# A change to a kernel

A Trainium2 kernel in Tile. Each change is traced through the code before it is run; then its result is given, and at the end why.

## The inputs

The reference program's inputs, by name, type and shape:

~~~text
x: float32 [4, 64, 256, 256]
L0_conv_c1_w: float32 [64, 64, 3, 3]
L0_conv_c1_b: float32 [64]
L0_conv_c2_w: float32 [128, 64]
L0_conv_c2_b: float32 [128]
L0_conv_sh_w: float32 [64, 1, 1, 3]
L0_conv_sh_b: float32 [64]
L0_conv_sv_w: float32 [64, 1, 3, 1]
L0_conv_sv_b: float32 [64]
L0_conv_gate_w: float32 [3, 64]
L0_conv_e0_w1: float32 [2, 64]
L0_conv_e0_b1: float32 [2]
L0_conv_e0_w2: float32 [2, 64]
L0_conv_e0_b2: float32 [2]
L0_conv_e0_w3: float32 [64, 2]
L0_conv_e0_b3: float32 [64]
L0_conv_e1_w1: float32 [4, 64]
L0_conv_e1_b1: float32 [4]
L0_conv_e1_w2: float32 [4, 64]
L0_conv_e1_b2: float32 [4]
L0_conv_e1_w3: float32 [64, 4]
L0_conv_e1_b3: float32 [64]
L0_conv_e2_w1: float32 [8, 64]
L0_conv_e2_b1: float32 [8]
L0_conv_e2_w2: float32 [8, 64]
L0_conv_e2_b2: float32 [8]
L0_conv_e2_w3: float32 [64, 8]
L0_conv_e2_b3: float32 [64]
L0_conv_proj_w: float32 [64, 64]
L0_conv_proj_b: float32 [64]
L1_conv_w1: float32 [64, 64, 3, 3]
L1_conv_b1: float32 [64]
L1_conv_gamma1: float32 [64]
L1_conv_beta1: float32 [64]
L1_conv_w2: float32 [64, 64, 3, 3]
L1_conv_b2: float32 [64]
L1_conv_gamma2: float32 [64]
L1_conv_beta2: float32 [64]
~~~

## The kernel

This version passes the check below.

~~~python
from collections import defaultdict
from contextlib import ExitStack
from itertools import zip_longest
import concourse.bass as bass
import concourse.tile as tile
from concourse import bass_isa, mybir
from concourse._compat import with_exitstack
F32 = mybir.dt.float32
F32R = mybir.dt.float32r
AF = mybir.ActivationFunctionType
ALU = mybir.AluOpType
AX = mybir.AxisListType
PSUM = bass.MemoryType.PSUM
DRAM = bass.MemoryType.DRAM
B, C, H, W = 4, 64, 256, 256
P = 128
NPAIR = H // 2
NSKEW = NPAIR + 1
PW = W + 2
GP = 2
GF = GP * W
NG = NPAIR // GP
NOCT = NG // 2
CG = 4
CPAIR = CG * GP
NCH = NG // CG
LOWS = (2, 4, 8)
NLOW = sum(LOWS)
GN_EPS = 1e-5
BN_EPS = 1e-5
KEEP = 14
QMAX = 127.0
ROUND = 12582912.0
@with_exitstack
def conv_preact_kernel(ctx: ExitStack, tc: tile.TileContext, io, col128, colset, col64):
    nc = tc.nc
    x_s = io["x"].rearrange("b c (two r) w -> b (c two) (r w)", two=2)
    out_v = io["out"].rearrange("b c (r two) w -> b two c r w", two=2)
    const = ctx.enter_context(tc.tile_pool(name="const", bufs=1))
    stat = ctx.enter_context(tc.tile_pool(name="stat", bufs=2))
    ring = ctx.enter_context(tc.tile_pool(name="ring", bufs=3))
    psum = ctx.enter_context(tc.tile_pool(name="psum", bufs=1, space=PSUM))
    dram = ctx.enter_context(tc.tile_pool(name="dram", bufs=1, space=DRAM))
    BANKS = {"c": 2, "a": 2, "p": 1, "k": 1, "o": 2}
    def bank(tag, name):
        return psum.tile([P, GP, W], F32, tag=tag, name=name, bufs=BANKS[tag])
    t1_d = [dram.tile([P, NPAIR, W], F32, name=f"t1_d{b}") for b in range(B)]
    y_d = [dram.tile([P, NPAIR, W], F32, name=f"y_d{b}") for b in range(B)]
    y_v = [t.rearrange("(slot c) (q half) w -> half slot c q w", slot=2, half=2) for t in y_d]
    h1_d = [dram.tile([P, NSKEW, W], F32, name=f"h1_d{b}") for b in range(B)]
    h2_d = [dram.tile([P, NPAIR, W], F32, name=f"h2_d{b}") for b in range(B)]
    def flat(t):
        return t.rearrange("p a b -> p (a b)")
    def chunk_in(name):
        return ring.tile([P, CPAIR + 2, PW], F32, tag="in", name=name)
    def dense_in(name, n):
        return flat(chunk_in(name))[:, 0 : n * W].rearrange("p (a b) -> p a b", b=W)
    layers = ExitStack()
    def split_tiles(pool, name):
        tiles = [
            [pool.tile([P, CPAIR + 1, PW], F32R, name=f"half_{name}{i}{j}", bufs=1) for j in range(2)]
            for i in range(2)
        ]
        for t in (*tiles[0], *tiles[1]):
            nc.gpsimd.memset(t.bitcast(F32)[:, :, 0 : PW : PW - 1], 0.0)
        return tiles
    halves = split_tiles(layers.enter_context(tc.tile_pool(name="halves1", bufs=1)), "1")
    work = layers.enter_context(tc.tile_pool(name="work", bufs=2))
    def chunk_out(name, tag, bufs):
        return work.tile([P, CPAIR, W], F32, tag=tag, name=name, bufs=bufs)
    low = work.tile([P, NG // 4, GF], F32, name="low", bufs=1)
    plan = defaultdict(list)
    def at(step, order, call, *args):
        plan[step, order].append((call, args))
    eps = const.tile([P, 1], F32, name="eps")
    nc.vector.memset(eps, GN_EPS)
    eps_bn = const.tile([P, 1], F32, name="eps_bn")
    nc.vector.memset(eps_bn, BN_EPS)
    ones = const.tile([P, P], F32, name="ones")
    nc.vector.memset(ones, 1.0)
    zeros = const.tile([P, PW], F32, name="zeros")
    nc.vector.memset(zeros, 0.0)
    m128 = const.tile([P, io["m128"].shape[1]], F32, name="m128")
    def c128(name):
        return m128[:, col128[name][0] : col128[name][1]]
    def conv_weights(w):
        return w.rearrange("p (k m o) -> p k m o", k=3, m=2)
    def column(name, n=1):
        return const.tile([P, n], F32, name=name)
    av = const.tile([P, 3, C], F32, name="av")
    sv_sum, sh_sum, sh_bias, tap_bias = (column(n) for n in ("sv_sum", "sh_sum", "sh_bias", "tap_bias"))
    end, ends = column("end", 2), column("ends", 2)
    outer = const.tile([P, W], F32, name="outer")
    wk = const.tile([P, 2, 2, 32], F32, name="wk")
    both = const.tile([P, P], F32, name="both")
    k_bias = column("k_bias")
    pw3 = const.tile([P, C], F32, name="pw3")
    pb3 = column("pb3", 3)
    wq = {n: const.tile([P, 6 * P], F32R, name=f"{n}_q") for n in ("w1", "w2")}
    w_scale = {n: column(f"scale_{n}") for n in ("w1", "w2")}
    sh = c128("sh")
    def weights():
        mset_t = chunk_out("mset", "o", 3)
        mset = flat(mset_t)[:, 0 : io["mset"].shape[1]]
        nc.sync.dma_start(mset, io["mset"])
        m64_t = chunk_out("m64", "o", 3)
        m64 = flat(m64_t)[0:C, 0 : io["m64"].shape[1]]
        nc.sync.dma_start(m64, io["m64"])
        def cset(name):
            return mset[:, colset[name][0] : colset[name][1]]
        def c64(name):
            return m64[:, col64[name][0] : col64[name][1]]
        nc.vector.tensor_tensor(flat(av), cset("c2_a"), cset("sv"), ALU.mult)
        nc.vector.tensor_reduce(sv_sum, c128("sv"), AX.X, ALU.add)
        nc.vector.tensor_reduce(sh_sum, sh, AX.X, ALU.add)
        nc.vector.tensor_scalar(sh_bias, sh_sum, c128("c2_ba"), c128("sh_b"), ALU.mult, ALU.add)
        nc.vector.tensor_scalar(tap_bias, sv_sum, sh_bias, c128("sv_b"), ALU.mult, ALU.add)
        for i in range(2):
            nc.vector.tensor_scalar(end[:, i : i + 1], sh[:, 2 * i : 2 * i + 1], c128("c2_ba"), None, ALU.mult)
        nc.vector.tensor_scalar(ends, end, sv_sum, None, ALU.mult)
        nc.vector.tensor_scalar(outer, zeros[:, 0:W], sh_bias, None, ALU.add)
        nc.vector.tensor_tensor(outer[:, 0 : W : W - 1], outer[:, 0 : W : W - 1], end, ALU.subtract)
        nc.vector.tensor_scalar(outer, outer, c128("sv_outer"), None, ALU.mult)
        nc.vector.memset(wk, 0.0)
        ps = bank("k", "ps_wk")
        nc.tensor.matmul(ps[:, 0, 0:NLOW], c64("c2_k"), c64("w2_t")[:, 0:NLOW], start=True, stop=True)
        for s in range(2):
            half = slice(s * C, s * C + C)
            for i in range(2):
                nc.vector.tensor_copy(wk[half, s, i, 16 * i : 16 * i + NLOW], ps[half, 0, 0:NLOW])
        nc.vector.memset(both, 0.0)
        ps = bank("p", "ps_kb")
        nc.tensor.matmul(ps[:, 0, 0:1], c64("w2_t"), c64("c2_bk"), start=True, stop=True)
        nc.vector.tensor_tensor(k_bias, ps[:, 0, 0:1], c128("e_b2"), ALU.add)
        ps = bank("o", "ps_pw3")
        nc.tensor.matmul(ps[:, 0, 0:C], c64("w3"), c64("proj_t")[:, 0:C], start=True, stop=True)
        nc.vector.tensor_copy(pw3, ps[:, 0, 0:C])
        ps = bank("o", "ps_pb3")
        nc.tensor.matmul(ps[:, 0, 0:3], c64("proj_t"), c64("b3"), start=True, stop=True)
        nc.vector.tensor_copy(pb3, ps[:, 0, 0:3])
        for name in ("w1", "w2"):
            w = cset(name)
            top = stat.tile([P, 1], F32, tag="s1", name=f"top_{name}")
            nc.vector.tensor_reduce(top, w, AX.X, ALU.max, apply_absolute_value=True)
            top_all = stat.tile([P, 1], F32, tag="s2", name=f"top_all_{name}")
            nc.gpsimd.partition_all_reduce(top_all, top, P, bass_isa.ReduceOp.max)
            scale = w_scale[name]
            nc.vector.tensor_scalar(scale, top_all, 1.0 / QMAX, None, ALU.mult)
            inv = stat.tile([P, 1], F32, tag="s3", name=f"inv_{name}")
            nc.vector.reciprocal(inv, scale)
            nc.vector.tensor_scalar(w, w, inv, ROUND, ALU.mult, ALU.add)
            nc.vector.tensor_scalar(w, w, ROUND, None, ALU.subtract)
            nc.vector.tensor_scalar(wq[name], w, QMAX, -QMAX, ALU.min, ALU.max)
    def combine(mv, n, avg, eps_t, out, name):
        mean = out[:, 0:1]
        ps = bank("k", f"ps_m_{name}")
        nc.tensor.matmul(ps[:, 0, 0:n], avg, mv[:, :, 0], start=True, stop=True)
        nc.vector.tensor_reduce(mean, ps[:, 0, 0:n], AX.X, ALU.add)
        nc.vector.tensor_scalar(mean, mean, 1.0 / n, None, ALU.mult)
        d = stat.tile([P, n], F32, tag="cd", name=f"d_{name}")
        nc.vector.tensor_scalar(d, mv[:, :, 0], mean, None, ALU.subtract)
        nc.vector.tensor_tensor(d, d, d, ALU.mult)
        nc.vector.tensor_tensor(d, d, mv[:, :, 1], ALU.add)
        ps = bank("p", f"ps_v_{name}")
        nc.tensor.matmul(ps[:, 0, 0:n], avg, d, start=True, stop=True)
        var = stat.tile([P, 1], F32, tag="cv", name=f"var_{name}")
        nc.vector.tensor_reduce(var, ps[:, 0, 0:n], AX.X, ALU.add)
        nc.scalar.activation(var, var, AF.Sqrt, bias=eps_t, scale=1.0 / n)
        nc.vector.reciprocal(out[:, 1:2], var)
    def group_norm(st, avg, out, name):
        mv = stat.tile([P, 1, 2], F32, tag="mv", name=f"mv_{name}")
        nc.vector.bn_aggr(mv[:, 0, :], flat(st))
        combine(mv, 1, avg, eps, out, name)
    def convolve(ps, w, tiles, i, n, matrices=(0, 1)):
        w = conv_weights(w)
        terms = [(kx, m, t) for m in matrices for kx in range(3) for t in tiles]
        for j, (kx, m, t) in enumerate(terms):
            nc.tensor.matmul(
                ps[:, 0:n, :],
                w[:, kx, m, :],
                t[:, i + m : i + m + n, kx : kx + W],
                start=(j == 0),
                stop=(j == len(terms) - 1),
            )
    def prepare(halves, y, k, a=0, e=CPAIR + 1):
        upper, lower = (t[:, a:e, 1 : 1 + W] for t in halves[k % 2])
        nc.scalar.activation(upper, y[:, a:e, :], AF.Copy)
        nc.vector.tensor_tensor(lower, y[:, a:e, :], upper.bitcast(F32), ALU.subtract)
    gn1, gn2, c1s, c1_bias = {}, {}, {}, {}
    bn1 = const.tile([P, B, 2], F32, name="bn1")
    bn2 = const.tile([P, B, 2], F32, name="bn2")
    st_x, x_in = {}, {}
    def stats_load(b, k, tag, bufs):
        x_in[b, k] = chunk_out(f"xs_in_{b}_{k}", tag, bufs)
        nc.sync.dma_start(flat(x_in[b, k]), x_s[b][:, k * CPAIR * W : (k + 1) * CPAIR * W])
    def stats_group(b, g):
        if g == 0:
            st_x[b] = stat.tile([P, NG, 6], F32, tag="st_x", name=f"st_x{b}")
        t = x_in[b, g // CG]
        i = g % CG * GP
        nc.vector.bn_stats(st_x[b][:, g, :], t[:, i : i + GP, :])
    def stats_end(b):
        own = stat.tile([P, 2], F32, tag="gx", name=f"gx_{b}")
        group_norm(st_x.pop(b), c128("avgx"), own, f"x{b}")
        gn1[b] = stat.tile([P, 2], F32, tag="gn1", name=f"gn1_{b}")
        ps = bank("k", f"ps_gx_{b}")
        nc.tensor.matmul(ps[:, 0, 0:2], c128("from_x"), own, start=True, stop=True)
        nc.vector.tensor_copy(gn1[b], ps[:, 0, 0:2])
        c1s[b] = stat.tile([P, 3, 3, C], F32, tag="c1s", name=f"c1s_{b}")
        nc.vector.tensor_scalar(
            c1s[b].rearrange("p a b c -> p (a b c)"), c128("c1"), gn1[b][:, 1:2], None, ALU.mult
        )
        for half in (slice(0, C), slice(C, P)):
            nc.vector.tensor_reduce(both[half, half], c1s[b][half].rearrange("p a b c -> p c (a b)"), AX.X, ALU.add)
        ps = bank("p", f"ps_cb_{b}")
        nc.tensor.matmul(ps[:, 0, 0:1], both, gn1[b][:, 0:1], start=True, stop=True)
        c1_bias[b] = stat.tile([P, 1], F32, tag="c1b", name=f"c1b_{b}")
        nc.vector.tensor_tensor(c1_bias[b], c128("c1_b"), ps[:, 0, 0:1], ALU.subtract)
    xs_of, hs, xss, k_sb, pooled, open_c, open_a = {}, {}, {}, {}, {}, {}, {}
    queued = mybir.DependencyInfo(mybir.DependencyClass.NoSync, mybir.DependencyReason.DATA)
    finished = mybir.DependencyInfo(mybir.DependencyClass.Sync, mybir.DependencyReason.DATA)
    tick = column("tick")
    phase, between, done = [], [], []
    def depend(ins, others, how):
        for i in others:
            tc.add_manual_dep(ins.ins, i.ins.name, how, reason="bank change")
    def divide(ins):
        if phase:
            last = phase.pop()
            depend(last, phase, queued)
            phase.clear()
            depend(ins, [last], queued)
            done[:] = [nc.gpsimd.memset(tick, 0.0)]
            depend(done[0], [last], finished)
        between[:] = [ins]
    def quarter(ps, out_half, in_half, w, rhs, at_out, **flags):
        o, i = (slice(h * C, h * C + C) for h in (out_half, in_half))
        ins = nc.tensor.matmul(ps[o, at_out[0] : at_out[1], :], w[i], rhs[i], **flags)
        if phase:
            depend(ins, phase[:1], queued)
        else:
            depend(ins, between, queued)
            depend(ins, done, finished)
        phase.append(ins)
    def rounds(*lists):
        for calls in zip_longest(*lists):
            for call in calls:
                if call:
                    quarter(*call[0], **call[1])
    def front_load(b, k):
        x = xs_of[b, k] = chunk_in(f"x_{b}_{k}")
        for half, slot, first in ((0, 1, 0), (0, 2, 1), (1, 0, -1), (1, 1, 2)):
            row, last = 2 * k * CPAIR + first, min(2 * (k + 1) * CPAIR, H - 1)
            if row < 0:
                row, slot = row + 4, slot + 2
            n = (last - row) // 4 + 1
            if slot == 0 or (half, slot) == (0, 1) or n > CG:
                n = min(n, CG + 1)
            else:
                n = min(n, CG)
            nc.sync.dma_start(
                x[half * C : half * C + C, slot : slot + 2 * n - 1 : 2, 1 : 1 + W],
                io["x"][b][:, row : row + 4 * n - 3 : 4, :],
            )
    def front_pad(b, k):
        x, mean = xs_of[b, k], gn1[b][:, 0:1]
        edges = zeros[:, 0 : 2 * CPAIR + 4].rearrange("p (a b) -> p a b", b=2)
        nc.gpsimd.tensor_scalar(x[:, :, 0 : PW : PW - 1], edges, mean, None, ALU.add)
        if k == 0:
            nc.gpsimd.tensor_scalar(x[C:P, 0, :], zeros[C:P], mean[C:P], None, ALU.add)
        if k == NCH - 1:
            nc.gpsimd.tensor_scalar(x[0:C, CPAIR + 1, :], zeros[0:C], mean[0:C], None, ALU.add)
    def conv_tile(b, n, t, in_half, first, last):
        ps, x = open_c[n, t], xs_of[b, n // 2]
        base = 4 * (n % 2) + 1
        if in_half == t:
            terms = ([(1, base), (2, base + 1)], [(0, base), (1, base + 1)])
        elif t == 0:
            terms = ([(0, base - 1)], [(2, base)])
        else:
            terms = ([(0, base + 1)], [(2, base + 2)])
        lists = []
        for out_half in range(2):
            calls = [(ky, kx, slot) for ky, slot in terms[out_half] for kx in range(3)]
            lists.append(
                [
                    (
                        (ps, out_half, in_half, c1s[b][:, ky, kx, :], x[:, slot : slot + 3 : 2, kx : kx + W], (0, GP)),
                        dict(start=(first and i == 0), stop=(last and i == len(calls) - 1)),
                    )
                    for i, (ky, kx, slot) in enumerate(calls)
                ]
            )
        return lists
    def front_conv_a(b, n):
        if n == 0:
            pooled[b] = stat.tile([P, NG], F32, tag="pooled", name=f"pooled_{b}")
        for t in range(2):
            open_c[n, t] = bank("c", f"ps_c_{b}_{n}_{t}")
        rounds(*conv_tile(b, n, 0, 0, True, False), *conv_tile(b, n, 1, 1, True, False))
    def front_conv_b(b, n):
        rounds(*conv_tile(b, n, 1, 0, False, True), *conv_tile(b, n, 0, 1, False, True))
        for t in range(2):
            h = hs[b, n, t] = work.tile([P, GP, W], F32, tag=f"h{t}", name=f"h_{b}_{n}_{t}", bufs=5)
            nc.scalar.activation(flat(h), flat(open_c.pop((n, t))), AF.Gelu, bias=c1_bias[b])
    def taps_lists(b, n, slot, in_half, first, last):
        ps = open_a[n, slot]
        own = [(hs[b, n, t], (0, GP), 0) for t in range(2)]
        above = [(hs[b, n - 1, 1], (0, 1), 1)] if n > 0 else []
        above += [(hs[b, n, 1], (1, 2), 0)]
        below = [(hs[b, n, 0], (0, 1), 1)]
        below += [(hs[b, n + 1, 0], (1, 2), 0)] if n < NOCT - 1 else []
        terms = {
            (0, 0): ([(1, [own[0]])], [(1, [own[1]])]),
            (0, 1): ([(2, [own[0]]), (0, above)], [(0, [own[0]]), (2, [own[1]])]),
            (1, 0): ([(0, [own[0]]), (2, [own[1]])], [(0, [own[1]]), (2, below)]),
            (1, 1): ([(1, [own[0]])], [(1, [own[1]])]),
        }[slot, in_half]
        lists = []
        for out_half in range(2):
            calls = [(tap, *piece) for tap, pieces in terms[out_half] for piece in pieces]
            lists.append(
                [
                    (
                        (ps, out_half, in_half, av[:, tap, :], h[:, q : q + to[1] - to[0], :], to),
                        dict(start=(first and i == 0), stop=(last and i == len(calls) - 1)),
                    )
                    for i, (tap, h, to, q) in enumerate(calls)
                ]
            )
        return lists
    def front_taps_a(b, n):
        for slot in range(2):
            open_a[n, slot] = bank("a", f"ps_a_{b}_{n}_{slot}")
        rounds(*taps_lists(b, n, 1, 0, True, False), *taps_lists(b, n, 0, 1, True, False))
    def front_taps_b(b, n):
        rounds(*taps_lists(b, n, 0, 0, False, True), *taps_lists(b, n, 1, 1, False, True))
        for slot in range(2):
            ps = open_a.pop((n, slot))
            t = work.tile([P, GP, W], F32, tag="t", name=f"t_{b}_{n}_{slot}")
            nc.scalar.activation(flat(t), flat(ps), AF.Identity, bias=tap_bias, scale=sh[:, 1:2])
            nc.vector.scalar_tensor_tensor(
                t[:, :, 1:W], ps[:, :, 0 : W - 1], sh[:, 0:1], t[:, :, 1:W], ALU.mult, ALU.add
            )
            nc.vector.scalar_tensor_tensor(
                t[:, :, 0 : W - 1], ps[:, :, 1:W], sh[:, 2:3], t[:, :, 0 : W - 1], ALU.mult, ALU.add
            )
            nc.vector.tensor_tensor(
                t[:, :, 0 : W : W - 1],
                t[:, :, 0 : W : W - 1],
                ends.unsqueeze(1).to_broadcast([P, GP, 2]),
                ALU.subtract,
            )
            if n == 0 and slot == 0:
                nc.vector.tensor_tensor(t[0:C, 0, :], t[0:C, 0, :], outer[0:C], ALU.subtract)
            if n == NOCT - 1 and slot == 1:
                nc.vector.tensor_tensor(t[C:P, 1, :], t[C:P, 1, :], outer[C:P], ALU.subtract)
            g = 2 * n + slot
            xss[b, g] = work.tile([P, GF], F32, tag="xs", name=f"xs_{b}_{g}", bufs=6)
            nc.scalar.activation(xss[b, g], flat(t), AF.Gelu, accum_out=pooled[b][:, g : g + 1])
    def front_k(b, j):
        ps = bank("k", f"ps_k_{b}_{j}")
        for t in range(2):
            for q in range(4):
                nc.tensor.matmul(
                    flat(ps)[32 * q : 32 * q + 32],
                    wk[:, q % 2, t, :],
                    flat(hs[b, 2 * j + q // 2, t]),
                    start=(t == 0),
                    stop=(t == 1),
                )
        k_sb[b, j] = work.tile([P, GF], F32, tag="k", name=f"k_{b}_{j}")
        nc.scalar.activation(k_sb[b, j], flat(ps), AF.Identity, bias=k_bias)
    def front_proj(b, n, slot):
        g = 2 * n + slot
        ps = bank("p", f"ps_p_{b}_{g}")
        divide(nc.tensor.matmul(flat(ps), c128("proj"), xss[b, g], start=True, stop=True))
        k, i = n // 2, 4 * (n % 2) + 1 + slot
        t1 = xs_of[b, k][:, i : i + 3 : 2, 1 : 1 + W]
        nc.vector.tensor_tensor(t1, ps, t1, ALU.add)
        if g % CG == CG - 1:
            nc.sync.dma_start(t1_d[b][:, k * CPAIR : (k + 1) * CPAIR, :], xs_of[b, k][:, 1 : CPAIR + 1, 1 : 1 + W])
    def front_divide(b, n):
        ps = bank("p", f"ps_n_{b}_{n}")
        divide(nc.tensor.matmul(ps[:, 0, 0:1], ones, ones[:, 0:1], start=True, stop=True))
    def front_q(b, j):
        ps = bank("k", f"ps_q_{b}_{j}")
        for q in range(4):
            nc.tensor.matmul(
                flat(ps)[32 * q : 32 * q + 32], c128("e_w1"), xss.pop((b, 4 * j + q)), start=True, stop=True
            )
        nc.vector.scalar_tensor_tensor(low[:, j, :], flat(ps), c128("e_b1"), k_sb.pop((b, j)), ALU.add, ALU.mult)
    wm, out_bias, ys, st_y = {}, {}, {}, {}
    def gate(b):
        psum_t = stat.tile([P, 1], F32, tag="s1", name=f"psum_{b}")
        nc.vector.tensor_reduce(psum_t, pooled.pop(b), AX.X, ALU.add)
        spread = stat.tile([P, P], F32, tag="spread", name=f"spread_{b}", bufs=1)
        nc.vector.tensor_scalar(spread, ones, psum_t, 1.0 / (H * W), ALU.mult, ALU.mult)
        ps = bank("o", f"ps_g_{b}")
        nc.tensor.matmul(ps[:, 0, 0:3], spread, c128("gate"), start=True, stop=True)
        lg = stat.tile([P, 3], F32, tag="lg", name=f"lg_{b}")
        nc.vector.tensor_copy(lg, ps[:, 0, 0:3])
        mx = stat.tile([P, 1], F32, tag="s2", name=f"mx_{b}")
        nc.vector.tensor_reduce(mx, lg, AX.X, ALU.max)
        nc.vector.tensor_scalar(lg, lg, mx, None, ALU.subtract)
        g = stat.tile([P, 3], F32, tag="gate", name=f"gate_{b}")
        nc.scalar.activation(g, lg, AF.Exp)
        tot = stat.tile([P, 1], F32, tag="s3", name=f"tot_{b}")
        nc.vector.tensor_reduce(tot, g, AX.X, ALU.add)
        nc.vector.reciprocal(tot, tot)
        nc.vector.tensor_scalar(g, g, tot, None, ALU.mult)
        keep = stat.tile([P, 3], F32, tag="keep", name=f"keep_{b}")
        beat = stat.tile([P, 2], F32, tag="beat", name=f"beat_{b}")
        for e in range(3):
            for n, o in enumerate(j for j in range(3) if j != e):
                nc.vector.tensor_tensor(
                    beat[:, n : n + 1], g[:, o : o + 1], g[:, e : e + 1], ALU.is_ge if o < e else ALU.is_gt
                )
            nc.vector.tensor_tensor(keep[:, e : e + 1], beat[:, 0:1], beat[:, 1:2], ALU.mult)
        nc.vector.tensor_scalar(keep, keep, -1.0, 1.0, ALU.mult, ALU.add)
        nc.vector.tensor_tensor(g, g, keep, ALU.mult)
        wm[b] = stat.tile([P, 2, C], F32, tag="wm", name=f"wm_{b}")
        for par in range(2):
            pick = stat.tile([P, 3], F32, tag="pick", name=f"pick_{b}_{par}")
            nc.vector.tensor_tensor(pick, g, c128(f"of_{par}"), ALU.mult)
            row = stat.tile([P, 1], F32, tag="row", name=f"row_{b}_{par}")
            nc.vector.tensor_reduce(row, pick, AX.X, ALU.add)
            nc.vector.tensor_scalar(wm[b][:, par, :], pw3, row, None, ALU.mult)
        pick = stat.tile([P, 3], F32, tag="pick", name=f"pick_{b}_b")
        nc.vector.tensor_tensor(pick, g, pb3, ALU.mult)
        out_bias[b] = stat.tile([P, 1], F32, tag="ob", name=f"ob_{b}")
        nc.vector.tensor_reduce(out_bias[b], pick, AX.X, ALU.add)
        nc.vector.tensor_tensor(out_bias[b], out_bias[b], c128("proj_b"), ALU.add)
    def out_load(b, k):
        ys[b, k] = chunk_out(f"y_{b}_{k}", "o", 3)
        nc.sync.dma_start(ys[b, k], t1_d[b][:, k * CPAIR : (k + 1) * CPAIR, :])
    def out_groups(b, j):
        if j == 0:
            st_y[b] = stat.tile([P, NG, 6], F32, tag="st_y", name=f"st_y{b}", bufs=1)
        pss = []
        for g in (2 * j, 2 * j + 1):
            q = slice(32 * (g % 4), 32 * (g % 4) + 32)
            ps = bank("o", f"ps_o_{b}_{g}")
            nc.tensor.matmul(flat(ps), flat(wm[b])[q], low[q, g // 4, :], start=True, stop=True)
            pss.append(ps)
        for g, ps in zip((2 * j, 2 * j + 1), pss):
            k, i = g // CG, g % CG // 2 * 4 + g % 2
            y = ys[b, k][:, i : i + 3 : 2, :]
            nc.vector.scalar_tensor_tensor(y, ps, out_bias[b], y, ALU.add, ALU.add)
            nc.vector.bn_stats(st_y[b][:, g, :], y)
            if g % CG == CG - 1:
                y = ys.pop((b, k))
                for half in range(2):
                    for slot in range(2):
                        nc.sync.dma_start(
                            y_v[b][half, slot][:, k * CG : (k + 1) * CG],
                            y[half * C : half * C + C, slot : CPAIR - 1 + slot : 2],
                        )
    def out_end(b):
        gn2[b] = const.tile([P, 3], F32, name=f"gn2_{b}")
        group_norm(st_y.pop(b), c128("avg4"), gn2[b][:, 0:2], f"y{b}")
        nc.vector.tensor_scalar(gn2[b][:, 2:3], gn2[b][:, 0:1], gn2[b][:, 1:2], -1.0, ALU.mult, ALU.mult)
    y_in, h_out, st_h = {}, {}, {}
    def conv1_load(b, k):
        y = y_in[b, k] = dense_in(f"yn_{b}_{k}", CPAIR + 1)
        a = 1 if k == 0 else 0
        nc.sync.dma_start(y[:, a : CPAIR + 1, :], y_d[b][:, k * CPAIR + a - 1 : (k + 1) * CPAIR, :])
    def conv1_prepare(b, k):
        y = y_in.pop((b, k))
        a = 1 if k == 0 else 0
        if k == 0:
            nc.gpsimd.memset(y[:, 0, :], 0.0)
        nc.scalar.activation(y[:, a:, :], y[:, a:, :], AF.Identity, bias=gn2[b][:, 2:3], scale=gn2[b][:, 1:2])
        prepare(halves, y, k)
    def conv1(b, s):
        if s == 0:
            st_h[b] = stat.tile([P, NG + 1, 6], F32, tag="st_h", name=f"st_h{b}")
        k, i = s // CG, s % CG * GP
        st = st_h[b]
        ps = bank("ca"[s % 2], f"ps_h_{b}_{s}")
        if s < NG:
            if i == 0:
                h_out[b] = chunk_out(f"h1_{b}_{k}", "s", 2)
            h = h_out[b][:, i : i + GP, :]
            convolve(ps, wq["w1"], halves[k % 2], i, GP)
            nc.scalar.activation(h, ps, AF.Identity, bias=c128("b1"), scale=w_scale["w1"])
            if s == 0:
                nc.vector.bn_stats(st[0:C, NG, :], h[0:C, 0, :])
                nc.vector.bn_stats(st[:, 0, :], h[:, 1, :])
            else:
                nc.vector.bn_stats(st[:, s, :], h)
            if s % CG == CG - 1:
                nc.scalar.dma_start(h1_d[b][:, k * CPAIR : (k + 1) * CPAIR, :], h_out.pop(b))
        else:
            h = stat.tile([P, 1, W], F32, tag="h_end", name=f"h_end_{b}")
            convolve(ps, wq["w1"], halves[(NCH - 1) % 2], CPAIR, 1, (0,))
            nc.scalar.activation(h, ps[:, 0:1, :], AF.Identity, bias=c128("b1"), scale=w_scale["w1"])
            nc.vector.bn_stats(st[C:P, NG, :], h[C:P, 0, :])
            nc.scalar.dma_start(h1_d[b][:, NPAIR:NSKEW, :], h)
            nc.vector.bn_aggr(bn1[:, b, :], flat(st_h.pop(b)))
    for k in range(NCH):
        stats_load(0, k, *(("s", 2), ("o", 3))[k % 2])
        if k == 0:
            nc.sync.dma_start(m128, io["m128"])
        for g in range(k * CG, (k + 1) * CG):
            stats_group(0, g)
    for k in range(2):
        front_load(0, k)
    weights()
    stats_end(0)
    for k in range(2):
        front_pad(0, k)
    F_STEPS = NOCT
    CONV1 = B * F_STEPS
    def plan_front(b):
        t = b * F_STEPS
        for k in range(NCH):
            if b > 0 or k >= 2:
                at(t + 2 * k - 1, 0, front_load, b, k)
                at(t + 2 * k - 1, 1, front_pad, b, k)
        for n in range(NOCT):
            at(t + n, 2, front_conv_a, b, n)
            at(t + n, 5, front_conv_b, b, n)
            at(t + n + 2, 6, front_taps_a, b, n)
            at(t + n + 2, 9, front_taps_b, b, n)
            at(t + n + 3, 3, front_proj, b, n, 0)
            at(t + n + 3, 7, front_proj, b, n, 1)
        for j in range(NG // 4):
            at(t + 2 * j + 3, 4, front_k, b, j)
            at(t + 2 * j + 4, 8, front_q, b, j)
        if b == 0:
            for n in range(3):
                at(n, 3, front_divide, b, n)
                at(n, 7, front_divide, b, n)
        at(t + NOCT + 2, 1, gate, b)
    def plan_stats(b, t, per):
        for k in range(NCH):
            at(t + int((k - 1) * CG / per), 0, stats_load, b, k, "s", 2)
        for g in range(NG):
            at(t + int(g / per), 10, stats_group, b, g)
        at(t + int(NG / per) + 1, 10, stats_end, b)
    def plan_out(b, t, per, order):
        for k in range(NCH):
            at(t + int((k - 1.5) * 2 / per) - 1, 0, out_load, b, k)
        for j in range(NG // 2):
            at(t + int(j / per), order, out_groups, b, j)
        at(t + int(NG / 2 / per) + 1, 10, out_end, b)
    def plan_conv1(b):
        t = CONV1 + b * (NG + 1)
        for k in range(NCH):
            at(CONV1 - 1 + 2 * k if b == 0 and k < 3 else t + 4 * k - 9, 0, conv1_load, b, k)
            at(t + (-1, 2)[k] if b == 0 and k < 2 else t + 4 * k - 4, 1, conv1_prepare, b, k)
        for s in range(NG + 1):
            at(t + s, 2, conv1, b, s)
    for b in range(B):
        plan_front(b)
        if b < B - 1:
            plan_stats(b + 1, b * F_STEPS + 2, 2.35)
        plan_out(b, (b + 1) * F_STEPS + 3, 1.25 if b < B - 1 else 0.25, 4)
        plan_conv1(b)
    for key in sorted(plan):
        for call, args in plan[key]:
            call(*args)
    def bn_affine(mv, gamma, beta, out, name):
        ms = stat.tile([P, 2], F32, tag="ms", name=f"ms_{name}")
        combine(mv, B, c128("avg2"), eps_bn, ms, name)
        nc.vector.tensor_tensor(out[:, 0:1], ms[:, 1:2], c128(gamma), ALU.mult)
        t = stat.tile([P, 1], F32, tag="s1", name=f"t_{name}")
        nc.vector.tensor_tensor(t, ms[:, 0:1], out[:, 0:1], ALU.mult)
        nc.vector.tensor_tensor(out[:, 1:2], c128(beta), t, ALU.subtract)
    h_in = {}
    chunks = [(b, k) for b in range(B) for k in range(NCH)]
    def conv2_load(i):
        b, k = chunks[i]
        h = h_in[i] = dense_in(f"h_{b}_{k}", CPAIR + 1)
        nc.sync.dma_start(h, h1_d[b][:, k * CPAIR : (k + 1) * CPAIR + 1, :])
    def conv2_prepare(i):
        b, k = chunks[i]
        h = h_in.pop(i)
        cuts = (0, GP + 1, CPAIR + 1) if i == 0 else (0, CPAIR + 1)
        for a, e in zip(cuts, cuts[1:]):
            nc.scalar.activation(h[:, a:e, :], h[:, a:e, :], AF.Relu, bias=ss1[:, 1:2], scale=ss1[:, 0:1])
            if k == 0 and a == 0:
                nc.gpsimd.memset(h[C:P, 0, :], 0.0)
            if k == NCH - 1:
                nc.gpsimd.memset(h[0:C, CPAIR, :], 0.0)
            prepare(halves2, h, k, a, e)
    for i in range(2):
        conv2_load(i)
    ss1 = const.tile([P, 2], F32, name="ss1")
    bn_affine(bn1, "g1", "be1", ss1, "bn1")
    layers.close()
    kept = ctx.enter_context(tc.tile_pool(name="kept", bufs=1, reuse_waits="tile"))
    halves_pool = ExitStack()
    halves2 = split_tiles(
        halves_pool.enter_context(tc.tile_pool(name="halves2", bufs=1, reuse_waits="tile")), "2"
    )
    conv2_prepare(0)
    h2 = {}
    def chunk_h2(b, k):
        h2[b, k] = kept.tile([P, CPAIR, W], F32, tag="h2", name=f"h2_{b}_{k}", bufs=KEEP)
        return h2[b, k]
    for i, (b, k) in enumerate(chunks):
        if k == 0:
            st = stat.tile([P, NG, 6], F32, tag="st_h", name=f"st_h2_{b}")
        h = chunk_h2(b, k)
        for n in range(CG):
            if n == 0 and i + 2 < len(chunks):
                conv2_load(i + 2)
            if n == 0 and i + 1 < len(chunks):
                conv2_prepare(i + 1)
            ps = bank("ca"[n % 2], f"ps_h2_{b}_{k}_{n}")
            convolve(ps, wq["w2"], halves2[k % 2], n * GP, GP)
            o = h[:, n * GP : (n + 1) * GP, :]
            nc.scalar.activation(o, ps, AF.Identity, bias=c128("b2"), scale=w_scale["w2"])
            nc.vector.bn_stats(st[:, k * CG + n, :], o)
        if i < len(chunks) - KEEP:
            nc.scalar.dma_start(h2_d[b][:, k * CPAIR : (k + 1) * CPAIR, :], h)
            del h2[b, k]
        if k == NCH - 1:
            nc.vector.bn_aggr(bn2[:, b, :], flat(st))
    steps = chunks[-KEEP:] + chunks[:-KEEP]
    shift = const.tile([P, B], F32, name="shift")
    ss2 = const.tile([P, 2], F32, name="ss2")
    y_of = {}
    halves_pool.close()
    end = ctx.enter_context(tc.tile_pool(name="end", bufs=2, reuse_waits="tile"))
    AHEAD = 4
    def end_load(i):
        b, k = steps[i]
        if i % 5 < 3:
            y_of[i] = dense_in(f"y_end_{b}_{k}", CPAIR)
        else:
            y_of[i] = end.tile([P, CPAIR, W], F32, tag="y", name=f"y_end_{b}_{k}")
        nc.sync.dma_start(y_of[i], y_d[b][:, k * CPAIR : (k + 1) * CPAIR, :])
    for i in range(AHEAD):
        end_load(i)
    bn_affine(bn2, "g2", "be2", ss2, "bn2")
    for b in range(B):
        nc.vector.tensor_scalar(shift[:, b : b + 1], gn2[b][:, 2:3], ss2[:, 1:2], None, ALU.add)
    for i, (b, k) in enumerate(steps):
        if i + AHEAD < len(steps):
            end_load(i + AHEAD)
        y, h = y_of.pop(i), h2.pop((b, k))
        v = end.tile([P, CPAIR, W], F32, tag="v", name=f"v_{b}_{k}")
        nc.scalar.activation(v, y, AF.Identity, bias=shift[:, b : b + 1], scale=gn2[b][:, 1:2])
        nc.vector.scalar_tensor_tensor(h, h, ss2[:, 0:1], v, ALU.mult, ALU.add)
        nc.vector.scalar_tensor_tensor(h, h, 0.0, y, ALU.max, ALU.add)
        for par in range(2):
            nc.sync.dma_start(out_v[b, par][:, k * CPAIR : (k + 1) * CPAIR, :], h[par * C : (par + 1) * C])
        j = i - 3 + KEEP
        if i >= 3 and j < len(steps):
            b2, k2 = steps[j]
            nc.sync.dma_start(chunk_h2(b2, k2), h2_d[b2][:, k2 * CPAIR : (k2 + 1) * CPAIR, :])
def _packed(parts, rows):
    import numpy as np
    at, cols, n = {}, [], 0
    for name, a in parts.items():
        a = np.asarray(a).reshape(rows, -1)
        at[name] = (n, n + a.shape[1])
        cols.append(a)
        n += a.shape[1]
    return np.ascontiguousarray(np.concatenate(cols, axis=1)), at
def _layout(a):
    import numpy as np
    f = np.float32
    def pair(t, taps):
        z = np.zeros_like(t[..., 0, :])
        return np.concatenate(
            [np.stack([z if k is None else t[..., k, :] for k in outs], -2) for outs in taps]
        )
    N = None
    TO_SKEWED = (((N, 0), (0, 1)), ((1, 2), (2, N)))
    TO_ALIGNED = (((1, 0), (0, N)), ((N, 2), (2, 1)))
    def conv(w, how):
        t = w.transpose(1, 3, 2, 0)
        return np.stack([pair(t, taps) for taps in how], 2)
    def twice(v):
        return np.concatenate([v, v])
    def diagonal(m):
        z = np.zeros_like(m)
        return np.concatenate([np.concatenate([m, z], 1), np.concatenate([z, m], 1)])
    def rank_rows(v):
        v = np.concatenate([v, np.zeros((16 - NLOW, v.shape[1]), f)])
        return np.tile(v, (8, 1))
    e = [{k: np.asarray(a[f"L0_conv_e{i}_{k}"]) for k in ("w1", "b1", "w2", "b2", "w3", "b3")} for i in range(3)]
    l0 = {k[8:]: np.asarray(v) for k, v in a.items() if k.startswith("L0_conv_")}
    l1 = {k[8:]: np.asarray(v) for k, v in a.items() if k.startswith("L1_conv_")}
    w1, w2 = (np.concatenate([x[k] for x in e]) for k in ("w1", "w2"))
    w3 = np.concatenate([x["w3"] for x in e], axis=1)
    low_b1, low_b2 = (np.concatenate([x[k] for x in e])[:, None] for k in ("b1", "b2"))
    sv = l0["sv_w"].reshape(C, 3)
    c2_a = l0["c2_w"][:C].T
    expert = np.repeat(np.arange(3), LOWS)
    of = np.zeros((2, 4, 2, 16, 3), f)
    for par in range(2):
        of[par, :, par, np.arange(NLOW), expert] = 1.0
    chan = np.arange(P) % C
    m128 = {
        "c1": twice(l0["c1_w"].transpose(1, 2, 3, 0)),
        "e_w1": diagonal(np.concatenate([w1.T, np.zeros((C, 16 - NLOW), f)], 1)),
        "proj": diagonal(l0["proj_w"].T),
        "avg4": (chan[:, None] // 2 == chan[None] // 2).astype(f) / 4,
        "avg2": (chan[:, None] == chan[None]).astype(f) / 2,
        "avgx": (np.arange(P)[:, None] // 4 == np.arange(P)[None] // 4).astype(f) / 4,
        "from_x": (np.arange(P)[:, None] == 2 * chan[None]).astype(f),
        "gate": twice(l0["gate_w"].T),
        "of_0": of[0], "of_1": of[1],
        "sh": twice(l0["sh_w"].reshape(C, 3)),
        "sv": twice(sv), "sv_outer": np.concatenate([sv[:, 0], sv[:, 2]]),
        "e_b1": rank_rows(low_b1), "e_b2": rank_rows(low_b2),
        "c1_b": twice(l0["c1_b"]), "c2_ba": twice(l0["c2_b"][:C]), "sh_b": twice(l0["sh_b"]),
        "sv_b": twice(l0["sv_b"]), "proj_b": twice(l0["proj_b"]),
        "b1": twice(l1["b1"]), "g1": twice(l1["gamma1"]), "be1": twice(l1["beta1"]),
        "b2": twice(l1["b2"]), "g2": twice(l1["gamma2"]), "be2": twice(l1["beta2"]),
    }
    mset = {
        "w1": conv(l1["w1"], TO_SKEWED), "w2": conv(l1["w2"], TO_ALIGNED),
        "c2_a": twice(np.stack([c2_a] * 3, 1)), "sv": twice(np.stack([sv.T] * C)),
    }
    m64 = {
        "c2_k": np.tile(l0["c2_w"][C:], (1, 2)),
        "c2_bk": l0["c2_b"][C:],
        "w2_t": rank_rows(w2).T,
        "w3": rank_rows(w3.T).T,
        "proj_t": np.tile(l0["proj_w"].T, (1, 2)),
        "b3": np.stack([x["b3"] for x in e], 1),
    }
    return _packed(m128, P), _packed(mset, P), _packed(m64, C)
def kernel(**inputs):
    import numpy as _np
    import concourse.bacc as _bacc
    from concourse.bass_utils import run_bass_kernel_spmd as _run
    (m128, col128), (mset, colset), (m64, col64) = _layout(inputs)
    arrays = {"x": _np.ascontiguousarray(inputs["x"]), "m128": m128, "mset": mset, "m64": m64}
    nc = _bacc.Bacc("TRN2", target_bir_lowering=False, num_devices=1, dynamic_dma_scratch_size=1024)
    io = {n: nc.dram_tensor(f"in_{n}", a.shape, F32, kind="ExternalInput").ap() for n, a in arrays.items()}
    io["out"] = nc.dram_tensor("out_0", (B, C, H, W), F32, kind="ExternalOutput").ap()
    with tile.TileContext(nc) as tc:
        conv_preact_kernel(tc, io, col128, colset, col64)
    r = _run(nc, [{f"in_{n}": a for n, a in arrays.items()}], core_ids=[0])
    return r.results[0]["out_0"]
~~~

## The check

Each version is built for the chip and then run in the instruction-level simulator with its race detector on. The run must end, and the outputs must be finite and agree with the reference within bounds. A version can fail by a data race, a semaphore race, a deadlock, NaN or inf, wrong values, a read of memory that it has not written, or a refusal by the build. The simulator fills memory that was never written with NaN and refuses most reads of bytes that still belong to an earlier tile. Tile gives a tile its slot at its first write; tiles of one tag take their slots in the order in which the code first writes them, while other ready work may be reordered; a deadlock over slots is found when the kernel is built.

## Change 1, to the kernel above

~~~diff
--- before.py
+++ after.py
@@ -182,10 +182,12 @@
                 start=(j == 0),
                 stop=(j == len(terms) - 1),
             )
-    def prepare(halves, y, k, a=0, e=CPAIR + 1):
+    def prepare(halves, y, k, a=0, e=CPAIR + 1, do=("upper", "lower")):
         upper, lower = (t[:, a:e, 1 : 1 + W] for t in halves[k % 2])
-        nc.scalar.activation(upper, y[:, a:e, :], AF.Copy)
-        nc.vector.tensor_tensor(lower, y[:, a:e, :], upper.bitcast(F32), ALU.subtract)
+        if "upper" in do:
+            nc.scalar.activation(upper, y[:, a:e, :], AF.Copy)
+        if "lower" in do:
+            nc.vector.tensor_tensor(lower, y[:, a:e, :], upper.bitcast(F32), ALU.subtract)
     gn1, gn2, c1s, c1_bias = {}, {}, {}, {}
     bn1 = const.tile([P, B, 2], F32, name="bn1")
     bn2 = const.tile([P, B, 2], F32, name="bn2")
@@ -466,12 +468,14 @@
         a = 1 if k == 0 else 0
         nc.sync.dma_start(y[:, a : CPAIR + 1, :], y_d[b][:, k * CPAIR + a - 1 : (k + 1) * CPAIR, :])
     def conv1_prepare(b, k):
-        y = y_in.pop((b, k))
+        y = y_in[b, k]
         a = 1 if k == 0 else 0
         if k == 0:
             nc.gpsimd.memset(y[:, 0, :], 0.0)
         nc.scalar.activation(y[:, a:, :], y[:, a:, :], AF.Identity, bias=gn2[b][:, 2:3], scale=gn2[b][:, 1:2])
-        prepare(halves, y, k)
+        prepare(halves, y, k, do=("upper",))
+    def conv1_lower(b, k):
+        prepare(halves, y_in.pop((b, k)), k, do=("lower",))
     def conv1(b, s):
         if s == 0:
             st_h[b] = stat.tile([P, NG + 1, 6], F32, tag="st_h", name=f"st_h{b}")
@@ -517,7 +521,7 @@
         for k in range(NCH):
             if b > 0 or k >= 2:
                 at(t + 2 * k - 1, 0, front_load, b, k)
-                at(t + 2 * k - 1, 1, front_pad, b, k)
+                at(t + 2 * k - 1, 6, front_pad, b, k)
         for n in range(NOCT):
             at(t + n, 2, front_conv_a, b, n)
             at(t + n, 5, front_conv_b, b, n)
@@ -550,6 +554,7 @@
         for k in range(NCH):
             at(CONV1 - 1 + 2 * k if b == 0 and k < 3 else t + 4 * k - 9, 0, conv1_load, b, k)
             at(t + (-1, 2)[k] if b == 0 and k < 2 else t + 4 * k - 4, 1, conv1_prepare, b, k)
+            at(t + (-1, 2)[k] if b == 0 and k < 2 else t + 4 * k - 4, 10, conv1_lower, b, k)
         for s in range(NG + 1):
             at(t + s, 2, conv1, b, s)
     for b in range(B):
@@ -558,9 +563,12 @@
             plan_stats(b + 1, b * F_STEPS + 2, 2.35)
         plan_out(b, (b + 1) * F_STEPS + 3, 1.25 if b < B - 1 else 0.25, 4)
         plan_conv1(b)
-    for key in sorted(plan):
-        for call, args in plan[key]:
-            call(*args)
+    with tc.manual_schedule(
+        engines={mybir.EngineType.SP, mybir.EngineType.DVE, mybir.EngineType.Pool}
+    ):
+        for key in sorted(plan):
+            for call, args in plan[key]:
+                call(*args)
     def bn_affine(mv, gamma, beta, out, name):
         ms = stat.tile([P, 2], F32, tag="ms", name=f"ms_{name}")
         combine(mv, B, c128("avg2"), eps_bn, ms, name)
~~~

### Trace

1. The diff, in its order.
   - `prepare` gains `do`, so the ACT copy into `upper` and the DVE subtract into `lower` can be issued apart. It touches `halves[k % 2]`.
   - `conv1_prepare` keeps `y_in[b, k]` and does only `upper`. New `conv1_lower` pops it and does `lower`. Both touch ring tag "in", 3 slots.
   - `front_pad` moves from order 1 to order 6 of step `t + 2 * k - 1`. It is Pool writes into `xs_of`.
   - `plan_conv1` adds `conv1_lower` at the step of `conv1_prepare`, order 10.
   - The replay loop goes under `tc.manual_schedule` for SP, DVE and Pool. Every DMA issued on `nc.sync` in the plan is affected, so tags "in", "s" and "o" are too.

   Constants: NPAIR 128, NG 64, NOCT 32, NCH 16, CPAIR 8, F_STEPS 32, CONV1 128.

2. `prepare`'s default `do` holds both names, so `conv2_prepare` is unchanged. The operands of the copy and the subtract are as before: SBUF, with the same slices. `conv1_lower` uses the same `k`, therefore the same pair of halves, and reads `upper` and `y` after their ACT writes in code order. Legal and complete.

3. Is `lower` written before its convolution reads it?
   - b=0, k=0: lower at (127, 10), `conv1(0, 0)` at (128, 2).
   - k=1: (130, 10), first read at s=4, (132, 2).
   - k=15: (128+56, 10), first read at s=60, step 188.
   - Reuse: k-2 is last read at t+4k-5, and `upper` overwrites at t+4k-4. The extra s=64 reads halves[1] at t+64, and the next batch's k=1 writes at t+65.

   The split keeps producer before consumer.

4. Does holding `y_in` until order 10 starve the "in" ring?
   - Load k=3 of b=0 at (131, 0) comes after the last reader of k=0, at (127, 10).
   - Load k=4 at 135 comes after the last reader of k=1, at (130, 10).
   - In general the load at t+4k-9 needs k-3, finished at t+4k-16.
   - Across batches, k=2 at t-1 needs the old k=15, finished at (t-9, 10).
   - Handover from the front: the load at 127 needs chunk 13 of b=3, whose last projection and store are at (126, 7). The loads at 129 and 131 come after chunks 14 and 15, finished at (128, 7) and (130, 7).

   All releases precede in code.

5. Does the moved `front_pad` still precede its readers? Chunk k is padded at (t+2k-1, 6). `front_conv_a` for n=2k reads it at (t+2k, 2). At step t+2k-1 the convolution uses chunk k-1. For b>0, k=0, it needs `gn1[b]`: `stats_end` falls at 32(b-1)+2+27+1 = 32(b-1)+30, order 10, and the pad at 32(b-1)+31. The columns and missing rows it writes do not coincide with the load's. Closed by `at(t + n, 2, front_conv_a, b, n)`.

6. The manual order itself. SP, DVE and Pool instructions now take the order the replay writes them, as the name and the `engines=` argument read; the body of `manual_schedule` is not printed. An SP load that must wait for a slot then holds everything written later on SP. For each SP load, does the release of its slot depend on a later SP instruction?

   `front_load`: chunk k at (t+2k-1, 0) needs chunk k-3. That chunk's last octet n=2k-5 is projected at (t+2k-2, 7), and its `t1_d` store is there on SP too, earlier. Good.

7. `stats_load`, tag "s", 2 slots: k=2 is at t+int(4/2.35) = t+1, order 0. It needs k=0's last group, g=3, at t+int(1.28) = t+1, order 10. The load is written before the read that frees its slot. That reader is `bn_stats` on DVE, however, not an SP instruction. DVE work between orders 0 and 10 of that step uses chunks loaded in earlier steps, so DVE can reach order 10 while SP waits. No cycle is seen here from this pair alone.

8. `out_load`, tag "o", `chunk_out(f"y_{b}_{k}", "o", 3)`: chunk k takes the slot of chunk k-3. That slot is freed by the four SP stores into `y_v`, written in `out_groups` when `g % CG == CG - 1`, i.e. j=2(k-3)+1=2k-5. For b<3, per=1.25:
   - k=3: load at t+int(3/1.25)-1 = t+1; chunk 0 stored at j=1, t+0. Fine.
   - k=4: load at t+int(4.0)-1 = t+3; chunk 1 stored at j=3, t+int(2.4) = t+2. Fine.
   - k=5: load at t+int(5.6)-1 = t+4, order 0; chunk 2 stored at j=5, t+int(4.0) = t+4, order 4.

   The load of chunk 5 comes before the stores of chunk 2 in the same step. For b=0, t=35: key (39, 0) against key (39, 4).

9. Can anything else free a slot? The "o" tag has three slots, held by chunks 2, 3 and 4. Chunks 3 and 4 finish later still. The earlier "o" tiles (`mset`, `m64`, the k-odd stats of batch 0) are long gone and add no slot. So the DMA for `y_0_5` on SP waits for the release of `y_0_2`. That release needs the `nc.sync.dma_start(y_v...)` of chunk 2, which stands behind it on SP. It is a cycle, independent of timing.

   Before the change, SP's ready stores could go ahead of the blocked load, as ready work may be reordered. `manual_schedule` takes that freedom away.

10. Last batch, per=0.25: load at t+8k-13, release at t+8k-20. No conflict. `conv1_prepare`'s ACT work and the PE order are not in the manual set. No missing write, bank conflict or new space demand was found.

11. Ranking: the dataflow edits close, and the fault is slot order on SP at step 39 (b=0, k=5), certain under in-order SP. Tile should find this slot cycle while scheduling, before anything runs. The expected outcome is a deadlock reported at build. What remains uncertain is only the unseen body of `manual_schedule`.

Verdict before the run: it deadlocks (chance of passing: 9 in 100).

### Result

The version deadlocked.

~~~text
DeadlockException: Deadlock detected!
Tile y_0_5_4065 (needed by I-4066, InstDMACopy from kernel.py::438) is waiting for a slot of tag 'o' of pool 'work' (bufs=3); all of that tag's slots are held by y_0_2_3490, y_0_3_3753, y_0_4_3966.
Tile ps_o_0_16_4329 (needed by I-4330, InstMatmult from kernel.py::446) is waiting for a slot of tag 'o' of pool 'psum' (bufs=2); all of that tag's slots are held by ps_o_0_14_4221, ps_o_0_15_4223.
Tile ps_k_1_3_4337 (needed by I-4338, InstMatmult from kernel.py::367) is waiting for a slot of tag 'k' of pool 'psum' (bufs=1); all of that tag's slots are held by ps_q_1_2_4266.
If the tiles on a line above must be live at the same time, raise bufs= for their tag or give some of them another tag.
  line 747, in kernel: with tile.TileContext(nc) as tc:
~~~

## Trying a fix

Steps 8 and 9 found it: y_0_5 waits on tag 'o', held by y_0_2, y_0_3 and y_0_4. The same slip hides at (118, 0), where y_3_0 needs y_2_12, stored at (119, 4). Out-loads must follow the stores that free their slots; the ps_o and ps_k waits are downstream.

~~~diff
--- before.py
+++ after.py
@@ -546,5 +546,5 @@
     def plan_out(b, t, per, order):
         for k in range(NCH):
-            at(t + int((k - 1.5) * 2 / per) - 1, 0, out_load, b, k)
+            at(t + max(int((k - 1.5) * 2 / per) - 1, -5), 5, out_load, b, k)
         for j in range(NG // 2):
             at(t + int(j / per), order, out_groups, b, j)
~~~

Order 5 puts each load behind the order-4 stores, including the equal-step cases k=5 and y_2_15 at step 119. The clamp moves y_3_0 from 118 to 126, after y_2_13's stores at 120 and before its use at 131. Loads for b<3 still lead their readers by at least two steps. The tag "s" loads wait only on DVE work that needs no later SP load. No space is added; the unprinted body of manual_schedule is the main risk. Chance of passing: 85 in 100.

The patched version passed the check.

The pass bears out order 5 and the clamp together; neither was tested alone, and the patched version was not run on a chip. Together they cure the slot deadlock for the check, with `manual_schedule` and the split `prepare` kept. Given up is some lead for loads: each is written later in its step, and `y_3_0` eight steps later. With `stats_load` left at order 0, tag "s" closed no cycle in this run.

## Why change 1 failed

The deciding rule is slot order: tiles of one tag are first written in code order, and under `manual_schedule` SP keeps the written order too, so a load must not stand ahead of the only stores that can free its slot. The body of `manual_schedule` is not printed; the runs support that reading. In the passing kernel, ready stores could go ahead of the blocked load.

By the code, `k=5` is not the only such load: for `b < 3` the loads of `k=7`, 10, 12 and 15 also stand at order 0 of the step that stores chunk `k-3` at order 4. A further cycle, at the batch boundary, comes from the code: before the patch `y_3_0` was written behind `y_2_14` and ahead of `y_2_15`, so it would have taken the slot of `y_2_12`. No message showed these, and they were not run separately.

On a chip. The build stops while the instructions are being ordered, so no program exists and nothing reaches a chip.

The trace in hindsight. Steps 8 and 9 decided it.

Step 10's "load at t+8k-13, release at t+8k-20. No conflict." holds only from k=3. For k=0 to 2 the slot comes from the batch before, whose stores lie at other steps. For k=0 the load at 131 - 13 = 118 precedes the stores at 99 + int(20.0) = 119.

Step 6 rested on the unprinted body of `manual_schedule`; the results bear out its reading for SP. Step 7's view that `stats_load` closes no cycle alone held: the patched version leaves it at order 0 and passed.

To carry over. When an engine that issues DMAs is pinned to written order, check for each load, batch boundaries included, that nothing which the release of its slot needs, directly or through another engine, is written after it on that engine.
